# A change to a kernel

A Trainium2 kernel in raw Bass. Each change is traced through the code before it is run; then its result is given, and at the end why.

## The inputs

The reference program's inputs, by name, type and shape:

~~~text
L0_attn_x: float32 [4, 1024, 128]
L0_attn_Wq: float32 [128, 128]
L0_attn_bq: float32 [128]
L0_attn_Wk: float32 [128, 128]
L0_attn_bk: float32 [128]
L0_attn_Wv: float32 [128, 128]
L0_attn_bv: float32 [128]
L0_attn_Wo: float32 [128, 128]
L0_attn_bo: float32 [128]
L0_attn_beta: float32 [16]
L0_attn_t: float32 [16]
L0_attn_ln_w: float32 [128]
L0_attn_ln_b: float32 [128]
L0_ffn_gate_w: float32 [128, 8]
L0_ffn_gate_b: float32 [8]
L0_ffn_expert_w: float32 [8, 128, 128]
L0_ffn_expert_b: float32 [8, 128]
L1_attn_wq: float32 [128, 64]
L1_attn_bq: float32 [64]
L1_attn_wk: float32 [128, 64]
L1_attn_bk: float32 [64]
L1_attn_wv: float32 [128, 64]
L1_attn_bv: float32 [64]
L1_attn_wo: float32 [64, 128]
L1_attn_bo: float32 [128]
L1_ffn_Wq: float32 [128, 128]
L1_ffn_routers: float32 [255, 128]
L1_ffn_leaf_keys: float32 [256, 128]
L1_ffn_leaf_values: float32 [256, 128]
L1_ffn_Wout_w: float32 [128, 128]
L1_ffn_Wout_b: float32 [128]
~~~

## The kernel

This version passes the check below. Parts that the changes do not touch are left out, as marked.

~~~python
from contextlib import ExitStack
import concourse.bass as bass
from concourse import mybir
F32 = mybir.dt.float32
BF16 = mybir.dt.bfloat16
I32 = mybir.dt.int32
ALU = mybir.AluOpType
ACT = mybir.ActivationFunctionType
AX = mybir.AxisListType
P = 128
B, N, D = 4, 1024, 128
TB = N // P
NT = B * TB
H, DH = 16, 8
NH = B * H
# ... lines 16 to 18 left out
E = 8
THRESHOLD = 0.1
DA = 64
DEPTH = 8
LEAVES = 2 ** DEPTH
NODES = LEAVES - 1
MASKED = -100000000000.0
PARTS = 3
TERMS = PARTS * PARTS * DH
MROW = 96
SIGMA_ROWS = 96
SLOTS = 3
# ... lines 31 to 41 left out
LOOPS = (NH - 1) // SLOTS - 1
COLS = DH + 1
PAIRS = [(kind, half) for kind in range(2) for half in range(2)]
def build(nc, a, out):
    with ExitStack() as ctx:
        def sb(name, shape, dt=F32):
            return ctx.enter_context(nc.sbuf_tensor(name, shape, dt))
# ... lines 49 to 51 left out
        w["ident"] = sb("ident", [P, P])
        w["x"] = sb("x_res", [P, NT, D])
        w["wt"] = sb("wt", [P, 4, D])
        w["bq"] = sb("bq_col", [P, 1])
        w["bk"] = sb("bk_col", [P, 1])
        w["bv"] = sb("bv_rows", [P, D])
# ... lines 58 to 60 left out
        w["f"] = sb("f_heads", [P, NH, TB, DH])
        w["bo"] = sb("bo_rows", [P, D])
        w["ln_w"] = sb("ln_w_rows", [P, D])
        w["ln_b"] = sb("ln_b_rows", [P, D])
        w["gate"] = sb("gate", [P, E])
        w["gate_b"] = sb("gate_b_rows", [P, E])
        w["experts"] = sb("experts", [P, E, D])
        w["expert_b"] = sb("expert_b", [E, D])
        w["qkv1"] = sb("qkv1", [P, 3, DA])
        w["b1"] = sb("b1_cols", [DA, 2])
        w["bv1"] = sb("bv1_rows", [P, DA])
        w["wo1"] = sb("wo1", [DA, D])
        w["bo1"] = sb("bo1_rows", [P, D])
        w["causal"] = sb("causal", [P, P])
        w["router"] = sb("router", [P, NODES])
        w["leaf"] = sb("leaf", [P, 2, D])
        w["bout"] = sb("bout_rows", [P, D])
        w["q_parts"] = dram("q_parts", [NH, PARTS, DH, N], BF16)
# ... lines 79 to 86 stand in the diff
        descend_tree(nc, w, out)
def alone(eng, passed):
    eng.sem_inc(passed, 1)
def known(value):
    return isinstance(value, int)
# ... lines 92 to 94 left out
def rounds(eng, parts):
    leads = [lead for lead, _ in parts]
    first, last = -max(leads), B - 1 - min(leads)
# ... lines 98 to 101 left out
    with eng.Fori(-min(leads), B - max(leads)) as r:
        for lead, part in parts:
            part(r + lead if lead else r)
    for r in range(B - max(leads), last + 1):
        for lead, part in parts:
            if r + lead < B:
                part(r + lead)
# ... lines 109 to 121 stand in the diff
        ident_ready = ctx.enter_context(nc.semaphore("ident_ready"))
        turned_ready = ctx.enter_context(nc.semaphore("turned_ready"))
# ... lines 124 to 130 stand in the diff
            for i, name in enumerate(("Wq", "Wk", "Wv", "Wo")):
                sp.dma_start(raw[:, i, :], a[f"L0_attn_{name}"]).then_inc(loaded, 16)
            for key in ("bq", "bk"):
                sp.dma_start(w[key][:, :], a[f"L0_attn_{key}"].rearrange("(p o) -> p o", o=1)).then_inc(loaded, 16)
            sp.dma_start(w["bv"][:, :], a["L0_attn_bv"].partition_broadcast(P)).then_inc(loaded, 16)
            sp.dma_start(bt[:, 0, :], a["L0_attn_beta"].partition_broadcast(P)).then_inc(loaded, 16)
            sp.dma_start(bt[:, 1, :], a["L0_attn_t"].partition_broadcast(P)).then_inc(loaded, 16)
# ... lines 138 to 166 stand in the diff
            pool.wait_ge(const_ready, 1)
            pool.affine_select(out=w["ident"][:, :], in_=w["ident"][:, :], compare_op=ALU.not_equal, fill=1.0,
                               base=0, pattern=[[-1, P]], channel_multiplier=1).then_inc(ident_ready, 1)
            pool.memset(w["eps"][:, :], EPS)
            pool.memset(w["causal"][:, :], 0.0).then_inc(const_ready, 1)
            pool.wait_ge(const_ready, 2)
            pool.affine_select(out=w["causal"][:, :], in_=w["causal"][:, :], compare_op=ALU.is_ge,
# ... lines 174 to 197 stand in the diff
            dve.tensor_scalar(bt[:, 0, :], bt[:, 0, :], float(DH) ** 0.5, None, ALU.mult).then_inc(shape_step, 1)
            dve.wait_ge(shape_step, 1)
            dve.tensor_tensor(bt[:, 1, :], bt[:, 0, :], bt[:, 1, :], ALU.mult).then_inc(shape_step, 1)
            dve.wait_ge(shape_step, 2)
            dve.tensor_tensor(bt[:, 2, :], bt[:, 0, :], bt[:, 0, :], ALU.mult).then_inc(shape_step, 1)
            dve.tensor_tensor(bt[:, 3, :], bt[:, 1, :], bt[:, 1, :], ALU.mult).then_inc(shape_step, 1)
            dve.wait_ge(shape_step, 4)
            for b in range(B):
                dve.tensor_scalar(w["shape"][:, b * H:(b + 1) * H, 0], bt[:, 0, :], 2.0, None, ALU.mult)
# ... lines 207 to 220 stand in the diff
            return ctx.enter_context(nc.sbuf_tensor(name, shape, dt))
        def sem(name):
            return ctx.enter_context(nc.semaphore(name))
        stats = sb("stats", [P, TB, 6])
        mv = sb("mean_var", [P, TB, 2])
        rstd = sb("rstd", [P, TB])
        lnv = sb("ln_var", [P, TB])
        h = sb("h", [P, TB, D])
        ht = sb("h_turned", [P, N])
        qk = sb("qk", [P, 2, N])
        rest = sb("rest", [P, 2, N])
        parts = sb("parts", [P, 2, PARTS, N], BF16)
        pt = ctx.enter_context(nc.psum_tensor("ps_turn", [P, 2, HALF], F32))
        pq = ctx.enter_context(nc.psum_tensor("ps_qk", [P, 2, 2, HALF], F32))
        pv = ctx.enter_context(nc.psum_tensor("ps_v", [P, 2, HALF], F32))
# ... lines 236 to 247 left out
        stored = sem("stored")
        x_done = sem("x_done")
        n_stores = 2 * PARTS
        block = ctx.enter_context(nc.Block())
        @block.vector
        def _(dve):
            def normalise(b):
                for t in range(TB):
                    dve.bn_stats(stats[:, t, :], w["x"][:, bass.ds(b * TB + t, 1), :].rearrange("p o d -> p (o d)"))\
# ... lines 257 to 267 left out
                for t in range(TB):
                    dve.tensor_scalar(h[:, t, :], w["x"][:, bass.ds(b * TB + t, 1), :].rearrange("p o d -> p (o d)"),
                                      mv[:, t, 0:1], rstd[:, t:t + 1], ALU.subtract, ALU.mult).then_inc(h_ready, 1)
            def split(b):
                for g in range(2):
                    wait(dve, v_ready, b * TB + (g + 1) * 4)
                    dst = w["v"][:, bass.ds(b * H, H), 4 * g:4 * g + 4, 0:DH].rearrange("p h t d -> p t h d")
                    dve.tensor_tensor(dst, pv[:, g, :].rearrange("p (t h d) -> p t h d", t=4, h=H),
                                      w["bv"][:, :].rearrange("p (h d) -> p h d", h=H).unsqueeze(1)
                                      .to_broadcast([P, 4, H, DH]), ALU.add).then_inc(v_done, 1)
                wait(dve, stored, b * (16 * n_stores))
# ... lines 279 to 289 left out
        @block.scalar
        def _(act):
            act.preload_act_table_set("natural_log_exp_and_others")
            with act.Fori(0, B) as b:
                act.wait_ge(mv_ready, b * TB + TB)
                act.activation(lnv[:, :], mv[:, :, 1], ACT.Ln, bias=w["eps"][:, 0:1]).then_inc(ln_ready, 1)
                act.wait_ge(ln_ready, b + 1)
                act.wait_ge(h_ready, b * TB)
                act.activation(rstd[:, :], lnv[:, :], ACT.Exp, scale=-0.5).then_inc(rstd_ready, 1)
                act.wait_ge(proj_ready, b * 4)
                act.wait_ge(v_ready, b * TB)
                for g in range(2):
                    act.wait_ge(turned, b * TB + 4 * (g + 1))
                    act.activation(ht[:, g * HALF:(g + 1) * HALF], pt[:, g, :], ACT.Copy).then_inc(ht_ready, 1)
                act.wait_ge(split_step, b * 10)
                for s in range(2):
                    for g in range(2):
                        act.wait_ge(proj_ready, b * 4 + (2 * s + g + 1))
                        act.activation(qk[:, s, g * HALF:(g + 1) * HALF], pq[:, s, g, :], ACT.Identity,
                                       bias=w["bq" if s == 0 else "bk"][:, 0:1]).then_inc(qk_ready, 1)
        @block.tensor
        def _(pe):
            with pe.Fori(0, B) as b:
                pe.wait_ge(ht_ready, b * 2)
                for t in range(TB):
                    pe.wait_ge(h_ready, b * TB + (t + 1))
                    pe.transpose(pt[:, t // 4, (t % 4) * P:(t % 4 + 1) * P], h[:, t, :], w["ident"][:, :])\
                      .then_inc(turned, 1)
                pe.wait_ge(ht_ready, b * 2 + 2)
                pe.wait_ge(qk_ready, b * 4)
                for s in range(2):
                    for g in range(2):
                        pe.matmul(pq[:, s, g, :], w["wt"][:, s, :], ht[:, g * HALF:(g + 1) * HALF],
                                  start=True, stop=True).then_inc(proj_ready, 1)
                pe.wait_ge(v_done, b * 2)
                for t in range(TB):
                    pe.matmul(pv[:, t // 4, (t % 4) * P:(t % 4 + 1) * P], ht[:, t * P:(t + 1) * P], w["wt"][:, 2, :],
                              start=True, stop=True).then_inc(v_ready, 1)
        @block.gpsimd
        def _(pool):
            with pool.Fori(0, B) as b:
                pool.wait_ge(h_ready, b * TB + TB)
                xs = w["x"][:, bass.ds(b * TB, TB), :].rearrange("p t d -> p (t d)")
# ... lines 333 to 344 stand in the diff
            return ctx.enter_context(nc.sbuf_tensor(name, shape, dt))
        def ps(name, shape, dt=F32):
# ... lines 347 to 354 stand in the diff
        mag = sb("magnitudes", [P, MAG_RING, N])
        run = sb("running_max", [P, SLOTS, N])
        grown = sb("grown", [P, GROWN_RING, N - VEC_COLS])
        sig = sb("sigma_weights", [P, SIG_RING, N])
        rowmax = sb("row_max", [P, TB])
        mrow = sb("max_rows", [TB, 2, P], BF16)
        sums = sb("sums", [P, HALF])
        rden = sb("rden", [P, 4, 4])
        quotient = sb("quotient", [P, 4, 2, DH])
        ps_tau = ps("ps_tau", [P, 2, 2, HALF])
# ... lines 365 to 372 stand in the diff
        grown_ready = sem("grown_ready")
        sqv_ready, sqp_ready = sem("vector_squares_ready"), sem("pool_squares_ready")
        ln_done, sig_done = sem("logs_ready"), sem("sigma_weights_ready")
        misc_ready, misc_done = sem("misc_ready"), sem("misc_read")
        mrow_ready, mrow_loaded = sem("mrow_ready"), sem("mrow_loaded")
        pv_done, sums_ready = sem("pv_done"), sem("sums_ready")
        acc_set, norm_step = sem("acc_set"), sem("norm_step")
        LOADED = 16 * (PARTS + 1)
        def misc_before(s):
            return 0 if isinstance(s, int) and s <= 1 else s * 4 - 5
        def stages(eng, stage):
            for s in range(SLOTS):
                stage(s, s, 0)
            with eng.Fori(0, LOOPS) as i:
                for k in range(SLOTS, 2 * SLOTS):
                    stage(i * SLOTS + k, k % SLOTS, i + k // SLOTS)
            for s in range((LOOPS + 1) * SLOTS, NH + 2):
                stage(s, s % SLOTS, s // SLOTS)
        def at(s, low, high):
            return not known(s) or low <= s <= high
        def tau_tile(s, slot, j):
            back = 1 if j >= TAU_SHIFT else 2
            if not at(s, back, NH - 1 + back):
                return None
            tile = (j - TAU_SHIFT) % TB
            return s - back, (slot - back) % SLOTS, tile, s * TB + (tile - back * TB)
# ... lines 399 to 412 stand in the diff
                wait(sp, misc_done, misc_uses)
                sp.dma_start(qop[MROW + 1:MROW + 2, slot, :], mrow[:, 1, :]).then_inc(mrow_loaded, 16)
            def stage(s, slot, turn):
                if at(s, 1, NH):
                    rows(s - 1, (slot - 1) % SLOTS, misc_before(s) + 3)
# ... lines 418 to 427 stand in the diff
            def turn_running(slot, half, before):
                wait(pe, misc_done, before)
                for t in range(4):
                    q = half * HALF + t * P
                    mm = pe.transpose(ps_misc[:, t * P:(t + 1) * P], run[:, slot, q:q + P], w["ident"][:, :])
                mm.then_inc(misc_ready, 1)
            def turn_maxima(before):
                pe.wait_ge(misc_done, before)
                pe.transpose(ps_misc[0:TB, 0:P], rowmax[:, :], w["ident"][:, :]).then_inc(misc_ready, 1)
            def turn_sums(v, before):
                pe.wait_ge(sums_ready, v + 1)
                pe.wait_ge(misc_done, before)
                for t in range(4):
                    mm = pe.transpose(ps_misc[:, t * P:(t + 1) * P], sums[:, t * P:(t + 1) * P], w["ident"][:, :])
                mm.then_inc(misc_ready, 1)
            def weigh(v, slot, j):
# ... lines 444 to 454 left out
                for q, (kind, half) in enumerate(PAIRS):
                    if kind in kinds:
                        tile = slot * TB + j
                        weights = tau[:, (tile - TB) % TAU_RING] if kind == 0 else sig[:, tile % SIG_RING]
                        mm = pe.matmul(ps_acc[32 * q:32 * q + COLS, :], vop[:, (slot - 1 + kind) % SLOTS, j, :],
# ... lines 460 to 462 left out
            def stage(s, slot, turn):
                before = misc_before(s)
                for j in range(TB):
                    keys = slice(j * P, (j + 1) * P)
                    def sigma_scores(half):
                        wait(pe, run_ready, s * (2 * TB) + (2 * j - 1 + half))
                        pe.matmul(ps_sig[:, half, :], kop[0:SIGMA_ROWS, slot, keys],
                                  qop[0:SIGMA_ROWS, slot, half * HALF:(half + 1) * HALF],
                                  start=True, stop=True).then_inc(sig_ready, 1)
                    if at(s, 0, NH - 1):
                        if j == 0:
                            pe.wait_ge(ops_loaded[slot], turn * LOADED + LOADED)
# ... lines 475 to 477 left out
                    if j == 0 and at(s, 1, NH):
                        turn_running((slot - 1) % SLOTS, 0, before)
                    if tile := tau_tile(s, slot, j):
# ... lines 481 to 484 left out
                        for half in range(2):
                            mm = pe.matmul(ps_tau[:, of % 2, half, :], kop[:, head_slot, of * P:(of + 1) * P],
                                           qop[:, head_slot, half * HALF:(half + 1) * HALF], start=True, stop=True)
# ... lines 488 to 490 left out
                    if j < PV_LAG:
                        if at(s, 1, NH + 1):
                            weigh(s - 1, (slot - 1) % SLOTS, j - PV_LAG + TB)
                    elif at(s, 0, NH):
                        weigh(s, slot, j - PV_LAG)
                    if at(s, 1, NH):
                        if j == 0:
                            turn_running((slot - 1) % SLOTS, 1, before + 1)
# ... lines 499 to 504 left out
        @block.vector
        def _(dve):
# ... lines 507 to 519 left out
            def result(n):
                return w["f"][:, bass.ds(n, 1), :, :].rearrange("p o (f t) d -> p t (o f) d", f=2)
            def over(g):
                return rden[:, :, g:g + 2].unsqueeze(3).to_broadcast([P, 4, 2, DH])
            def invert(v, before):
                dve.wait_ge(misc_ready, before + 1)
                wait(dve, norm_step, v * 2)
                dve.reciprocal(rden[:, :, :], turned[:, :, :, DH]).then_inc(norm_step, 1)
            def divide(v):
                dve.wait_ge(norm_step, v * 2 + 1)
                if at(v, 0, NH - 1):
                    dve.tensor_tensor(result(v), turned[:, :, 2:4, 0:DH], over(2), ALU.mult)
                dve.tensor_tensor(quotient[:, :, :, :], turned[:, :, 0:2, 0:DH] if at(v, 1, NH)
                                  else turned[:, :, 2:4, 0:DH], over(0) if at(v, 1, NH) else over(2),
# ... lines 534 to 593 left out
        @block.scalar
        def _(act):
# ... lines 596 to 606 left out
            def stage(s, slot, turn):
                for j in range(TB):
# ... lines 609 to 611 left out
                    if tile := tau_tile(s, slot, j):
# ... lines 613 to 615 left out
                        act.activation(tau[:, (head_slot * TB + of) % TAU_RING, :],
                                       ps_tau[:, of % 2, :, :].rearrange("p h q -> p (h q)"),
                                       ACT.Exp, scale=float(DH) ** -0.5).then_inc(tau_done, 1)
                    if j % CHUNK == 1:
# ... lines 620 to 623 left out
                        elif at(s, 1, NH):
                            chunk(s - 1, (slot - 1) % SLOTS, c + TB // CHUNK)
# ... lines 626 to 628 left out
        @block.gpsimd
        def _(pool):
            def copy_shape(n, slot):
                pool.tensor_copy(shape[:, slot, :], w["shape"][:, bass.ds(n, 1), :].rearrange("p o c -> p (o c)"))\
                    .then_inc(head_copied, 1)
            def grow(s, slot, j):
# ... lines 635 to 638 left out
                u = mag[:, tile % MAG_RING, VEC_COLS:N]
                pool.tensor_scalar(grown[:, tile % GROWN_RING, :], u, 1.0, shape[:, slot, 0:1], ALU.mult, ALU.add)\
                    .then_inc(grown_ready, 1)
            def stage(s, slot, turn):
                if not at(s, 0, NH - 1):
                    return
                for j in range(TB):
                    tile = slot * TB + j
                    if j == 2:
# ... lines 648 to 650 left out
                        pool.tensor_copy(vop[:, slot, :, :], w["v"][:, bass.ds(s, 1), :, :]
                                         .rearrange("p o t c -> p (o t) c")).then_inc(head_copied, 1)
                        if at(s, 0, NH - 2):
                            copy_shape(s + 1, (slot + 1) % SLOTS)
                    if j + 1 < TB:
                        grow(s, slot, j + 1)
                    elif at(s, 0, NH - 2):
                        pool.wait_ge(head_copied, s * 2 + 3)
                        grow(s + 1, (slot + 1) % SLOTS, 0)
                    wait(pool, pv_done, s * TB + (j - SIG_RING + 1))
                    pool.wait_ge(grown_ready, s * TB + (j + 1))
# ... lines 662 to 672 stand in the diff
            stages(pool, stage)
def take_stats(dve, tile_of, stats, mv, stats_ready, mv_ready, before, passed):
    for t in range(TB):
        dve.bn_stats(stats[:, t, :], tile_of(t)).then_inc(stats_ready, 1)
    dve.wait_ge(stats_ready, before + TB)
# ... lines 678 to 685 left out
def four(rows):
    return rows[:, :].unsqueeze(1).to_broadcast([P, 4, rows.shape[-1]])
def mix_experts(nc, w):
    with ExitStack() as ctx:
        def sb(name, shape, dt=F32):
            return ctx.enter_context(nc.sbuf_tensor(name, shape, dt))
        def sem(name):
            return ctx.enter_context(nc.semaphore(name))
        f = sb("f_tile", [P, TB, H, DH])
        turned_sb = sb("turned_sb", [P, 2, N])
        y = sb("y", [P, TB, D])
        yn = sb("y_normed", [P, TB, D])
        z = sb("z", [P, TB, D])
# ... lines 699 to 710 left out
        weight_t = sb("gate_weight_t", [E, N])
        ps_t = ctx.enter_context(nc.psum_tensor("ps_mt", [P, 2, HALF], F32))
        ps_y = ctx.enter_context(nc.psum_tensor("ps_my", [P, 2, HALF], F32))
        ps_e = ctx.enter_context(nc.psum_tensor("ps_me", [P, 2, 2, HALF], F32))
# ... lines 715 to 724 left out
        block = ctx.enter_context(nc.Block())
        def xt(b, t):
            return w["x"][:, bass.ds(b * TB + t, 1), :].rearrange("p o d -> p (o d)")
        @block.scalar
        def _(act):
            def take_weights(b):
                wait(act, bias_ready, b * TB)
                for g in range(2):
                    act.wait_ge(turned, b * 3 * TB + (2 * TB + 4 * (g + 1)))
                    act.activation(weight_t[:, g * HALF:(g + 1) * HALF], ps_t[0:E, g, :], ACT.Copy)\
                       .then_inc(turned_read, 1)
            def take_turned(b, use, read, before):
                for g in range(2):
                    act.wait_ge(turned, b * 3 * TB + (use * TB + 4 * (g + 1)))
                    wait(act, read, before)
                    act.activation(turned_sb[:, use, g * HALF:(g + 1) * HALF], ps_t[:, g, :], ACT.Copy)\
                       .then_inc(turned_read, 1)
            def normal_and_gate(b):
                wait(act, turned, b * 3 * TB)
                alone(act, w["act_passed"])
                act.activation(f[:, :, :, :].rearrange("p t h d -> p h t d"), w["f"][:, bass.ds(b * H, H), :, :],
                               ACT.Copy).then_inc(f_copied, 1)
                take_turned(b, 0, y_ready, b * TB)
                take_rstd(act, w, mv[:, 0], lnv[:, 0], rstd[:, 0], mv_ready[0], ln_ready[0], rstd_ready[0], b)
                take_rstd(act, w, mv[:, 1], lnv[:, 1], rstd[:, 1], mv_ready[1], ln_ready[1], rstd_ready[1], b)
                take_turned(b, 1, e_ready, b * 2 * TB)
                act.wait_ge(gate_step, b * GATE + 3)
                act.activation(prob[:, :, :], lg[:, :, :], ACT.Exp).then_inc(exp_ready, 1)
            act.preload_act_table_set("natural_log_exp_and_others")
            rounds(act, [(0, take_weights), (1, normal_and_gate)])
        @block.tensor
        def _(pe):
            def project(b):
                pe.wait_ge(f_copied, b + 1)
                wait(pe, turned_read, b * 6)
                for t in range(TB):
                    pe.transpose(ps_t[:, t // 4, (t % 4) * P:(t % 4 + 1) * P], f[:, t].rearrange("p h d -> p (h d)"),
                                 w["ident"][:, :]).then_inc(turned, 1)
# ... lines 763 to 767 left out
            def gate(b):
                for t in range(TB):
                    pe.wait_ge(z_ready, b * TB + (t + 1))
                    pe.transpose(ps_t[:, t // 4, (t % 4) * P:(t % 4 + 1) * P], z[:, t, :], w["ident"][:, :])\
# ... lines 772 to 774 left out
                for t in range(TB):
                    pe.matmul(ps_y[:, 0, t * E:(t + 1) * E], turned_sb[:, 1, t * P:(t + 1) * P], w["gate"][:, :],
                              start=True, stop=True).then_inc(gate_ready, 1)
            def experts(pair):
                def part(b):
                    for half in range(2):
                        wait(pe, e_step, b * TB * E + max(0, 2 * E * (pair - 1) + E * (half + 1)))
                        for t in (2 * pair, 2 * pair + 1):
                            pe.matmul(ps_e[:, t % 2, half, :], turned_sb[:, 1, t * P:(t + 1) * P],
                                      w["experts"][:, 4 * half:4 * half + 4, :], start=True, stop=True).then_inc(e_ready, 1)
                return part
            def biases(b):
                pe.wait_ge(gate_step, b * GATE + GATE)
                for t in range(TB):
                    pe.transpose(ps_t[0:E, t // 4, (t % 4) * P:(t % 4 + 1) * P], weight[:, t, :], w["ident"][:, :])\
                      .then_inc(turned, 1)
                pe.wait_ge(turned_read, b * 6 + 6)
                for t in range(TB):
                    pe.matmul(ps_y[:, t // 4, (t % 4) * P:(t % 4 + 1) * P], weight_t[:, t * P:(t + 1) * P],
                              w["expert_b"][:, :], start=True, stop=True).then_inc(bias_ready, 1)
            rounds(pe, [(0, experts(0)), (0, biases), (1, project), (0, experts(1)), (0, experts(2)),
                        (0, experts(3)), (1, gate)])
        @block.gpsimd
        def _(pool):
            with pool.Fori(0, B) as b:
                for g in range(2):
                    xs = w["x"][:, bass.ds(b * TB + 4 * g, 4), :]
                    pool.tensor_tensor(xs, xs, four(w["ln_b"]), ALU.add).then_inc(x_biased, 1)
        @block.vector
        def _(dve):
            def project(b):
                wait(dve, yn_ready, b * (TB + 1))
                for g in range(2):
                    dve.wait_ge(y_ready, b * TB + 4 * (g + 1))
                    dve.tensor_tensor(y[:, 4 * g:4 * g + 4, :], ps_y[:, g, :].rearrange("p (t d) -> p t d", t=4),
                                      four(w["bo"]), ALU.add).then_inc(y_biased, 1)
                dve.wait_ge(y_biased, b * 2 + 2)
                take_stats(dve, lambda t: y[:, t, :], stats[:, 0], mv[:, 0], stats_ready[0], mv_ready[0], b * TB, w["dve_passed"])
            def mix(b):
# ... lines 814 to 819 left out
                for g in range(2):
                    ins = dve.tensor_tensor(yn[:, 4 * g:4 * g + 4, :], yn[:, 4 * g:4 * g + 4, :], four(w["ln_w"]), ALU.mult)
# ... lines 822 to 824 left out
                xs = w["x"][:, bass.ds(b * TB, TB), :].rearrange("p t d -> p (t d)")
# ... lines 826 to 835 left out
            def gate(b):
# ... lines 837 to 841 left out
                def each(v):
                    return v.unsqueeze(2).to_broadcast([P, TB, E])
                dve.wait_ge(gate_ready, b * TB + TB)
                then(dve.tensor_tensor(lg[:, :, :], ps_y[:, 0, 0:TB * E].rearrange("p (t e) -> p t e", t=TB),
                                       w["gate_b"][:, :].unsqueeze(1).to_broadcast([P, TB, E]), ALU.add))
# ... lines 847 to 860 left out
            def experts(pair):
                def part(b):
                    done = 2 * E * pair
                    if pair == 1:
                        dve.wait_ge(bias_added, b * 2 + 2)
                    for e in range(E):
                        for t in (2 * pair, 2 * pair + 1):
                            if e > 0:
                                dve.wait_ge(e_step, b * TB * E + (done - 1))
                            if e % 4 == 0:
                                dve.wait_ge(e_ready, b * 2 * TB + (4 * pair + 2 * (e // 4) + t % 2 + 1))
                            dve.scalar_tensor_tensor(out=xt(b, t), in0=ps_e[:, t % 2, e // 4, (e % 4) * D:(e % 4 + 1) * D],
                                                     scalar=weight[:, t, e:e + 1], in1=xt(b, t),
                                                     op0=ALU.mult, op1=ALU.add).then_inc(e_step, 1)
                            done += 1
                return part
            def biases(b):
                dve.wait_ge(e_step, b * TB * E + 2 * E)
                for g in range(2):
                    dve.wait_ge(bias_ready, b * TB + 4 * (g + 1))
                    xs = w["x"][:, bass.ds(b * TB + 4 * g, 4), :]
                    dve.tensor_tensor(xs, xs, ps_y[:, g, :].rearrange("p (t d) -> p t d", t=4), ALU.add)\
                       .then_inc(bias_added, 1)
            rounds(dve, [(0, experts(0)), (0, biases), (1, project), (0, experts(1)), (1, mix), (0, experts(2)),
                         (1, normalise), (0, experts(3)), (1, gate)])
def attend_causal(nc, w):
    with ExitStack() as ctx:
        def sb(name, shape, dt=F32):
            return ctx.enter_context(nc.sbuf_tensor(name, shape, dt))
        def ps(name, shape, dt=F32):
            return ctx.enter_context(nc.psum_tensor(name, shape, dt))
        def sem(name):
            return ctx.enter_context(nc.semaphore(name))
# ... lines 894 to 918 left out
        block = ctx.enter_context(nc.Block())
# ... lines 920 to 922 left out
        def _(dve):
# ... lines 924 to 938 left out
            def add(b, i):
                dve.wait_ge(x_biased, b * 2 + (1 if i < 4 else 2))
                dve.wait_ge(add_ready, b * TB + (i + 1))
                dve.tensor_tensor(xt(b, i), xt(b, i), ps_x[:, 0:D], ALU.add).then_inc(x_done, 1)
# ... lines 943 to 965 left out
            def begin(b):
                dve.wait_ge(v_ready, b * TB + TB)
                dve.tensor_tensor(v[:, :, :], ps_x[:, :].rearrange("p (t d) -> p t d", t=TB),
                                  w["bv1"][:, :].unsqueeze(1).to_broadcast([P, TB, DA]), ALU.add).then_inc(v_done, 1)
# ... lines 970 to 981 left out
        def _(act):
            def mixed_half(b, i):
                act.wait_ge(m_turned, b * TB + (i + 1))
                act.activation(mixed_t[:, i % 2, :], ps_x[0:DA, P:2 * P], ACT.Copy).then_inc(m_copied, 1)
            def steps(b, tiles):
                for i in tiles:
                    act.wait_ge(max_step, b * 2 * TB + (2 * i + 2))
                    act.activation(prob[:, i % 2, 0:(i + 1) * P],
                                   ps_s[:, i % 2, :, :].rearrange("p f k -> p (f k)")[:, 0:(i + 1) * P], ACT.Exp,
                                   bias=shift[:, i:i + 1], scale=float(DA) ** -0.5, accum_out=total[:, i:i + 1])\
                       .then_inc(exp_ready, 1)
                    if i >= 2:
                        mixed_half(b, i - 2)
            def begin(b):
                for g in range(2):
                    act.wait_ge(turned, b * TB + 4 * (g + 1))
                    act.activation(zt[:, g * HALF:(g + 1) * HALF], ps_t[:, g, :], ACT.Copy).then_inc(zt_ready, 1)
                for s in range(2):
                    for g in range(2):
                        act.wait_ge(proj_ready, b * 4 + (2 * s + g + 1))
                        act.activation(qk[:, s, g * HALF:(g + 1) * HALF], ps_s[0:DA, s, g, :], ACT.Identity,
                                       bias=w["b1"][:, s:s + 1]).then_inc(qk_ready, 1)
                steps(b, range(EARLY))
            def rstd_of(b):
                take_rstd(act, w, mv, lnv, rstd, mv_ready, ln_ready, rstd_ready, b)
            def end(b):
                steps(b, range(EARLY, TB))
                mixed_half(b, TB - 2)
                mixed_half(b, TB - 1)
            act.preload_act_table_set("natural_log_exp_and_others")
            rounds(act, [(0, begin), (1, rstd_of), (0, end)])
        @block.gpsimd
        def _(pool):
            with pool.Fori(0, B) as b:
                pool.wait_ge(z_ready, b * TB + TB)
                for g in range(2):
                    xs = w["x"][:, bass.ds(b * TB + 4 * g, 4), :]
                    pool.tensor_tensor(xs, xs, four(w["bo1"]), ALU.add).then_inc(x_biased, 1)
        @block.tensor
        def _(pe):
            with pe.Fori(0, B) as b:
# ... lines 1023 to 1065 left out
                def turn_mixed(i):
# ... lines 1067 to 1069 left out
                    pe.transpose(ps_x[0:DA, P:2 * P], mixed[:, i % 2, :], w["ident"][:, :]).then_inc(m_turned, 1)
# ... lines 1071 to 1090 left out
def descend_tree(nc, w, out):
    with ExitStack() as ctx:
        def sb(name, shape, dt=F32):
            return ctx.enter_context(nc.sbuf_tensor(name, shape, dt))
        def ps(name, shape, dt=F32):
            return ctx.enter_context(nc.psum_tensor(name, shape, dt))
        def sem(name):
            return ctx.enter_context(nc.semaphore(name))
# ... lines 1099 to 1113 left out
        add_ready, x_biased, x_done, stored = sem("d_add"), sem("d_x_biased"), sem("d_x_done"), sem("d_stored")
        block = ctx.enter_context(nc.Block())
# ... lines 1116 to 1119 left out
        def _(dve):
# ... lines 1121 to 1153 left out
        def _(act):
            def branch(b):
                take_rstd(act, w, mv, lnv, rstd, mv_ready, ln_ready, rstd_ready, b)
                for g in range(2):
                    act.wait_ge(turned, b * TB + 4 * (g + 1))
                    act.activation(zt[:, g * HALF:(g + 1) * HALF], ps_t[:, g, :], ACT.Copy).then_inc(zt_ready, 1)
                for g in range(4):
                    act.wait_ge(logit_ready, b * TB + 2 * (g + 1))
                    alone(act, w["act_passed"])
                    act.activation(right[:, bass.ds(b, 1), 2 * g:2 * g + 2, 0:NODES].rearrange("p o t n -> p (o t) n"),
                                   ps_g[:, g % 2, :].rearrange("p (t n) -> p t n", t=2)[:, :, 0:NODES], ACT.Sigmoid)\
                       .then_inc(right_ready, 1)
            def take_leaves(b):
                for g in range(4):
                    act.wait_ge(leaf_turned, b * 4 + (g + 1))
                    act.activation(reach_t[:, 2 * g:2 * g + 2, :, :].rearrange("p t i d -> p (t i d)"),
                                   ps_l[:, g % 2, :], ACT.Copy).then_inc(leaf_copied, 1)
            rounds(act, [(1, branch), (0, take_leaves)])
        @block.gpsimd
        def _(pool):
            with pool.Fori(0, B) as b:
                pool.wait_ge(z_ready, b * TB + TB)
                for g in range(2):
                    xs = w["x"][:, bass.ds(b * TB + 4 * g, 4), :]
                    pool.tensor_tensor(xs, xs, four(w["bout"]), ALU.add).then_inc(x_biased, 1)
        @block.tensor
        def _(pe):
# ... lines 1181 to 1193 left out
            def leaves(b):
# ... lines 1195 to 1212 left out
        def _(sp):
            with sp.Fori(0, B) as b:
                sp.wait_ge(x_done, b * 2 + 2)
                sp.dma_start(out[bass.ds(b, 1)].rearrange("o (t p) d -> p (o t) d", p=P),
                             w["x"][:, bass.ds(b * TB, TB), :]).then_inc(stored, 16)
            sp.wait_ge(stored, 16 * B)
# ... lines 1219 to 1236 left out
~~~

## The check

Each version is built for the chip and then run in the instruction-level simulator with its race detector on. The run must end, and the outputs must be finite and agree with the reference within bounds. A version can fail by a data race, a semaphore race, a deadlock, NaN or inf, wrong values, a read of memory that it has not written, or a refusal by the build. The simulator fills memory that was never written with NaN and refuses most reads of bytes that still belong to an earlier tile. The race detector takes semaphore waits and drains, with what follows from them, as order. Queue order serves between TensorE's matmuls and transposes, except in the row-tile case below; on another engine it does not order a compute instruction's write after an earlier compute instruction's read, whatever the distance. It also counts as data races, when nothing orders them, two engines on one PSUM bank and 32-partition quadrant, reads included; two matmuls from different row tiles of one tiling mode into one bank and quadrant; and two Pool instructions in which different Q7 cores both read or both write the same 16 partitions, the cores being counted from each operand's start partition. A wait on an engine's compute instruction covers its earlier compute instructions. Most reads of SBUF or PSUM bytes last written under another tensor's name are refused, padding included.

## Change 1, to the kernel above

~~~diff
--- before.py
+++ after.py
@@ -79,8 +79,14 @@
         w["k_parts"] = dram("k_parts", [NH, PARTS, DH, N], BF16)
         for engine in ("dve", "pool", "sp", "pe", "act"):
             w[f"{engine}_passed"] = ctx.enter_context(nc.semaphore(f"{engine}_passed"))
+        w["qop"] = sb("q_operand", [P, SLOTS, N], BF16)
+        w["kop"] = sb("k_operand", [P, SLOTS, N], BF16)
+        w["ops_loaded"] = [ctx.enter_context(nc.semaphore(f"ops_loaded{slot}")) for slot in range(SLOTS)]
+        w["later_loaded"] = ctx.enter_context(nc.semaphore("later_loaded"))
+        w["tree_raw"] = sb("tree_raw", [P, 6, D])
         load_weights(nc, a, w)
         project_heads(nc, a, w)
+        prepare_tree(nc, w)
         attend_heads(nc, a, w)
         mix_experts(nc, w)
         attend_causal(nc, w)
@@ -109,13 +115,6 @@
 def load_weights(nc, a, w):
     with ExitStack() as ctx:
         raw = ctx.enter_context(nc.sbuf_tensor("raw_w", [P, 4, D], F32))
-        tree = ctx.enter_context(nc.sbuf_tensor("raw_tree", [P, 6, D], F32))
-        tree_t = ctx.enter_context(nc.sbuf_tensor("tree_t", [P, 5, D], F32))
-        turned_tree = ctx.enter_context(nc.psum_tensor("turned_tree", [P, 2, 4, D], F32))
-        made = ctx.enter_context(nc.psum_tensor("made", [P, 2, 512], F32))
-        tree_ready = ctx.enter_context(nc.semaphore("tree_ready"))
-        made_ready = ctx.enter_context(nc.semaphore("made_ready"))
-        loaded2 = ctx.enter_context(nc.semaphore("loaded2"))
         bt = ctx.enter_context(nc.sbuf_tensor("beta_t", [P, 4, H], F32))
         turned = ctx.enter_context(nc.psum_tensor("turned_w", [P, 4, D], F32))
         loaded = ctx.enter_context(nc.semaphore("loaded"))
@@ -124,7 +123,6 @@
         shape_step = ctx.enter_context(nc.semaphore("shape_step"))
         const_ready = ctx.enter_context(nc.semaphore("const_ready"))
         n_loads = 9 + B
-        n_loads2 = 22
         block = ctx.enter_context(nc.Block())
         @block.sync
         def _(sp):
@@ -138,29 +136,6 @@
             for b in range(B):
                 sp.dma_start(w["x"][:, b * TB:(b + 1) * TB, :],
                              a["L0_attn_x"][b].rearrange("(t p) d -> p t d", p=P)).then_inc(loaded, 16)
-        @block.scalar
-        def _(act):
-            def rows_of(name):
-                return a[name].partition_broadcast(P)
-            def column(name):
-                return a[name].rearrange("(p o) -> p o", o=1)
-            routers, leaves = a["L1_ffn_routers"], a["L1_ffn_leaf_values"]
-            for dst, src in (
-                (tree[:, 0, :], routers[0:P, :]), (tree[0:NODES - P, 1, :], routers[P:NODES, :]),
-                (tree[:, 2, :], leaves[0:P, :]), (tree[:, 3, :], leaves[P:LEAVES, :]),
-                (tree[:, 4, :], a["L1_ffn_Wout_w"]), (tree[:, 5, :], a["L1_ffn_Wq"]),
-                (w["bo"][:, :], rows_of("L0_attn_bo")), (w["ln_w"][:, :], rows_of("L0_attn_ln_w")),
-                (w["ln_b"][:, :], rows_of("L0_attn_ln_b")), (w["gate"][:, :], a["L0_ffn_gate_w"]),
-                (w["gate_b"][:, :], rows_of("L0_ffn_gate_b")),
-                (w["experts"][:, :, :], a["L0_ffn_expert_w"].rearrange("e i o -> i e o")),
-                (w["expert_b"][:, :], a["L0_ffn_expert_b"]),
-                (w["qkv1"][:, 0, :], a["L1_attn_wq"]), (w["qkv1"][:, 1, :], a["L1_attn_wk"]),
-                (w["qkv1"][:, 2, :], a["L1_attn_wv"]),
-                (w["b1"][:, 0:1], column("L1_attn_bq")), (w["b1"][:, 1:2], column("L1_attn_bk")),
-                (w["bv1"][:, :], rows_of("L1_attn_bv")), (w["wo1"][:, :], a["L1_attn_wo"]),
-                (w["bo1"][:, :], rows_of("L1_attn_bo")), (w["bout"][:, :], rows_of("L1_ffn_Wout_b")),
-            ):
-                act.dma_start(dst, src).then_inc(loaded2, 16)
         @block.gpsimd
         def _(pool):
             pool.memset(w["ident"][:, :], 0.0).then_inc(const_ready, 1)
@@ -174,24 +149,16 @@
                                fill=MASKED * float(DA) ** 0.5, base=0, pattern=[[-1, P]], channel_multiplier=1)\
                 .then_inc(const_ready, 1)
             pool.memset(w["v"][:, :, :, DH:COLS], 2.0)
+            pool.memset(w["qop"][64:P, :, :], 0.0)
+            pool.memset(w["kop"][64:P, :, :], 0.0).then_inc(const_ready, 1)
+            pool.wait_ge(const_ready, 4)
+            pool.memset(w["kop"][MROW:MROW + 2, :, :], 1.0)
         @block.tensor
         def _(pe):
             pe.wait_ge(ident_ready, 1)
             pe.wait_ge(loaded, 16 * n_loads)
             for i in range(4):
                 pe.transpose(turned[:, i, :], raw[:, i, :], w["ident"][:, :]).then_inc(turned_ready, 1)
-            pe.wait_ge(loaded2, 16 * n_loads2)
-            for i in range(5):
-                rows = NODES - P if i == 1 else P
-                pe.transpose(turned_tree[:, i // 4, i % 4, 0:rows], tree[0:rows, i, :], w["ident"][0:rows, 0:rows])\
-                  .then_inc(turned_ready, 1)
-            pe.wait_ge(tree_ready, 2)
-            pe.matmul(made[:, 0, 0:NODES], tree[:, 5, :],
-                      tree_t[:, 0:2, :].rearrange("p i d -> p (i d)")[:, 0:NODES], start=True, stop=True)\
-              .then_inc(made_ready, 1)
-            for i in range(2):
-                pe.matmul(made[:, 1, i * D:(i + 1) * D], tree_t[:, 2 + i, :], tree_t[:, 4, :], start=True, stop=True)\
-                  .then_inc(made_ready, 1)
         @block.vector
         def _(dve):
             dve.wait_ge(loaded, 16 * n_loads)
@@ -207,14 +174,38 @@
                 dve.tensor_tensor(w["shape"][:, b * H:(b + 1) * H, 1], bt[:, 2, :], bt[:, 3, :], ALU.add)
             dve.wait_ge(turned_ready, 4)
             dve.tensor_copy(w["wt"][:, :, :], turned[:, :, :])
-            dve.wait_ge(turned_ready, 9)
-            dve.tensor_copy(tree_t[:, 0:4, :].rearrange("p i d -> p (i d)")[:, 0:NODES],
-                            turned_tree[:, 0, :, :].rearrange("p i d -> p (i d)")[:, 0:NODES])
-            dve.tensor_copy(tree_t[:, 2:4, :], turned_tree[:, 0, 2:4, :]).then_inc(tree_ready, 1)
-            dve.tensor_copy(tree_t[:, 4, :], turned_tree[:, 1, 0, :]).then_inc(tree_ready, 1)
-            dve.wait_ge(made_ready, 3)
-            dve.tensor_copy(w["router"][:, :], made[:, 0, 0:NODES])
-            dve.tensor_copy(w["leaf"][:, :, :].rearrange("p i d -> p (i d)"), made[:, 1, 0:2 * D])
+LATER = 22
+def load_later(sp, a, w):
+    tree = w["tree_raw"]
+    def rows_of(name):
+        return a[name].partition_broadcast(P)
+    def column(name):
+        return a[name].rearrange("(p o) -> p o", o=1)
+    routers, leaves = a["L1_ffn_routers"], a["L1_ffn_leaf_values"]
+    for dst, src in (
+        (tree[:, 0, :], routers[0:P, :]), (tree[0:NODES - P, 1, :], routers[P:NODES, :]),
+        (tree[:, 2, :], leaves[0:P, :]), (tree[:, 3, :], leaves[P:LEAVES, :]),
+        (tree[:, 4, :], a["L1_ffn_Wout_w"]), (tree[:, 5, :], a["L1_ffn_Wq"]),
+        (w["bo"][:, :], rows_of("L0_attn_bo")), (w["ln_w"][:, :], rows_of("L0_attn_ln_w")),
+        (w["ln_b"][:, :], rows_of("L0_attn_ln_b")), (w["gate"][:, :], a["L0_ffn_gate_w"]),
+        (w["gate_b"][:, :], rows_of("L0_ffn_gate_b")),
+        (w["experts"][:, :, :], a["L0_ffn_expert_w"].rearrange("e i o -> i e o")),
+        (w["expert_b"][:, :], a["L0_ffn_expert_b"]),
+        (w["qkv1"][:, 0, :], a["L1_attn_wq"]), (w["qkv1"][:, 1, :], a["L1_attn_wk"]),
+        (w["qkv1"][:, 2, :], a["L1_attn_wv"]),
+        (w["b1"][:, 0:1], column("L1_attn_bq")), (w["b1"][:, 1:2], column("L1_attn_bk")),
+        (w["bv1"][:, :], rows_of("L1_attn_bv")), (w["wo1"][:, :], a["L1_attn_wo"]),
+        (w["bo1"][:, :], rows_of("L1_attn_bo")), (w["bout"][:, :], rows_of("L1_ffn_Wout_b")),
+    ):
+        sp.dma_start(dst, src).then_inc(w["later_loaded"], 16)
+def load_operands(sp, w, n, slot):
+    qop, kop, done = w["qop"], w["kop"], w["ops_loaded"][slot]
+    for i in range(PARTS):
+        sp.dma_start(qop[i * PARTS * DH:(i + 1) * PARTS * DH, slot, :],
+                     w["q_parts"][bass.ds(n, 1), i].to_broadcast([PARTS, DH, N])).then_inc(done, 16)
+    sp.dma_start(kop[0:TERMS, slot, :],
+                 w["k_parts"][bass.ds(n, 1)].rearrange("o j d t -> (o j d) t").unsqueeze(0)
+                 .to_broadcast([PARTS, PARTS * DH, N])).then_inc(done, 16)
 def project_heads(nc, a, w):
     with ExitStack() as ctx:
         def sb(name, shape, dt=F32):
@@ -333,12 +324,53 @@
                 pool.tensor_tensor(xs, xs, h[:, :, :].rearrange("p t d -> p (t d)"), ALU.add).then_inc(x_done, 1)
         @block.sync
         def _(sp):
-            with sp.Fori(0, B) as b:
+            def store(b):
                 for s, scratch in enumerate((w["q_parts"], w["k_parts"])):
                     sp.wait_ge(split_step, b * 10 + 5 * (s + 1))
                     for i in range(PARTS):
                         sp.dma_start(scratch[bass.ds(b * H, H), i], parts[:, s, i, :]).then_inc(stored, 16)
+            load_later(sp, a, w)
+            store(0)
+            sp.wait_ge(stored, 16 * n_stores)
+            for n in range(SLOTS):
+                load_operands(sp, w, n, n)
+            with sp.Fori(1, B) as b:
+                store(b)
             sp.wait_ge(stored, 16 * n_stores * B)
+def prepare_tree(nc, w):
+    with ExitStack() as ctx:
+        tree = w["tree_raw"]
+        tree_t = ctx.enter_context(nc.sbuf_tensor("tree_t", [P, 5, D], F32))
+        turned_tree = ctx.enter_context(nc.psum_tensor("turned_tree", [P, 2, 4, D], F32))
+        made = ctx.enter_context(nc.psum_tensor("made", [P, 2, 512], F32))
+        turned_ready = ctx.enter_context(nc.semaphore("tree_turned"))
+        tree_ready = ctx.enter_context(nc.semaphore("tree_ready"))
+        made_ready = ctx.enter_context(nc.semaphore("made_ready"))
+        block = ctx.enter_context(nc.Block())
+        @block.tensor
+        def _(pe):
+            pe.wait_ge(w["later_loaded"], 16 * LATER)
+            for i in range(5):
+                rows = NODES - P if i == 1 else P
+                pe.transpose(turned_tree[:, i // 4, i % 4, 0:rows], tree[0:rows, i, :], w["ident"][0:rows, 0:rows])\
+                  .then_inc(turned_ready, 1)
+            pe.wait_ge(tree_ready, 2)
+            pe.matmul(made[:, 0, 0:NODES], tree[:, 5, :],
+                      tree_t[:, 0:2, :].rearrange("p i d -> p (i d)")[:, 0:NODES], start=True, stop=True)\
+              .then_inc(made_ready, 1)
+            for i in range(2):
+                pe.matmul(made[:, 1, i * D:(i + 1) * D], tree_t[:, 2 + i, :], tree_t[:, 4, :], start=True, stop=True)\
+                  .then_inc(made_ready, 1)
+        @block.vector
+        def _(dve):
+            dve.wait_ge(turned_ready, 5)
+            dve.tensor_copy(tree_t[:, 0:4, :].rearrange("p i d -> p (i d)")[:, 0:NODES],
+                            turned_tree[:, 0, :, :].rearrange("p i d -> p (i d)")[:, 0:NODES])
+            dve.tensor_copy(tree_t[:, 2:4, :], turned_tree[:, 0, 2:4, :]).then_inc(tree_ready, 1)
+            dve.tensor_copy(tree_t[:, 4, :], turned_tree[:, 1, 0, :]).then_inc(tree_ready, 1)
+            dve.wait_ge(made_ready, 3)
+            dve.tensor_copy(w["router"][:, :], made[:, 0, 0:NODES])
+            dve.tensor_copy(w["leaf"][:, :, :].rearrange("p i d -> p (i d)"), made[:, 1, 0:2 * D])
 def attend_heads(nc, a, w):
     with ExitStack() as ctx:
         def sb(name, shape, dt=F32):
@@ -347,8 +379,7 @@
             return ctx.enter_context(nc.psum_tensor(name, shape, dt))
         def sem(name):
             return ctx.enter_context(nc.semaphore(name))
-        qop = sb("q_operand", [P, SLOTS, N], BF16)
-        kop = sb("k_operand", [P, SLOTS, N], BF16)
+        qop, kop, ops_loaded = w["qop"], w["kop"], w["ops_loaded"]
         vop = sb("v_operand", [P, SLOTS, TB, COLS])
         shape = sb("shape_operand", [P, SLOTS, 2])
         tau = sb("tau_weights", [P, TAU_RING, N])
@@ -365,8 +396,6 @@
         ps_sig = ps("ps_sig", [P, 2, HALF])
         ps_misc = ps("ps_misc", [P, HALF])
         ps_acc = ps("ps_acc", [P, HALF])
-        idle_rows_ready = sem("idle_rows_ready")
-        ops_loaded = [sem(f"ops_loaded{slot}") for slot in range(SLOTS)]
         head_copied = sem("head_copied")
         tau_ready, tau_done = sem("tau_scores_ready"), sem("tau_weights_ready")
         sig_ready, mag_ready, run_ready = sem("sig_scores_ready"), sem("magnitudes_ready"), sem("running_max_ready")
@@ -399,14 +428,6 @@
         block = ctx.enter_context(nc.Block())
         @block.sync
         def _(sp):
-            def load(n, slot):
-                for i in range(PARTS):
-                    sp.dma_start(qop[i * PARTS * DH:(i + 1) * PARTS * DH, slot, :],
-                                 w["q_parts"][bass.ds(n, 1), i].to_broadcast([PARTS, DH, N]))\
-                      .then_inc(ops_loaded[slot], 16)
-                sp.dma_start(kop[0:TERMS, slot, :],
-                             w["k_parts"][bass.ds(n, 1)].rearrange("o j d t -> (o j d) t").unsqueeze(0)
-                             .to_broadcast([PARTS, PARTS * DH, N])).then_inc(ops_loaded[slot], 16)
             def rows(n, slot, misc_uses):
                 wait(sp, mrow_ready, n + 1)
                 sp.dma_start(qop[MROW:MROW + 1, slot, :], mrow[:, 0, :]).then_inc(mrow_loaded, 16)
@@ -418,10 +439,7 @@
                 if at(s, 2, NH - 2):
                     wait(sp, tau_ready, s * TB - TB)
                     alone(sp, w["sp_passed"])
-                    load(s + 1, (slot + 1) % SLOTS)
-            sp.wait_ge(idle_rows_ready, 3)
-            for n in range(SLOTS):
-                load(n, n)
+                    load_operands(sp, w, s + 1, (slot + 1) % SLOTS)
             stages(sp, stage)
         @block.tensor
         def _(pe):
@@ -662,11 +680,6 @@
                     u = mag[:, tile % MAG_RING, VEC_COLS:N]
                     pool.tensor_tensor(sig[:, tile % SIG_RING, VEC_COLS:N], u, grown[:, tile % GROWN_RING, :], ALU.mult)\
                         .then_inc(sqp_ready, 1)
-            pool.memset(qop[:, :, :], 0.0).then_inc(idle_rows_ready, 1)
-            pool.memset(kop[:, :, :], 0.0).then_inc(idle_rows_ready, 1)
-            pool.wait_ge(idle_rows_ready, 2)
-            pool.memset(kop[MROW:MROW + 2, :, :], 1.0).then_inc(idle_rows_ready, 1)
-            pool.wait_ge(idle_rows_ready, 3)
             copy_shape(0, 0)
             pool.wait_ge(head_copied, 1)
             grow(0, 0, 0)
~~~

### Trace

1. Hunks in order.
- build: `qop`, `kop` ([P, 3, 1024] bf16), `ops_loaded[0..2]`, `later_loaded` and `tree_raw` move to kernel scope; `prepare_tree` is called after `project_heads`.
- load_weights: tree buffers, `turned_tree`, `made`, `tree_ready`, `made_ready`, `loaded2` removed.
- `n_loads2` removed.
- The 22 ScalarE-queue DMAs removed.
- Pool gains memsets of `qop[64:P]`, `kop[64:P]`, a wait `const_ready` 4, and a memset of `kop[96:98]`; PE tree work removed.
- DVE tree copies removed; `load_later` and `load_operands` added.
- project_heads SP: `load_later`, `store(0)`, a wait, three `load_operands`, then `Fori(1, B)`.
- `prepare_tree`: new block with the tree work.
- attend_heads: uses the shared `qop`, `kop`, `ops_loaded`; `idle_rows_ready`, `load`, the SP prologue and the Pool memsets removed.

2. Count of `const_ready`. `ident` memset gives 1, `causal` memset 2, the causal `affine_select` 3, the `kop[64:P]` memset 4. The wait for 4 is met only by that last increment. It orders the 1.0 write on `kop[96:98]` after the 0.0 write on the same rows, and covers the earlier `qop` memset. All increments come from Pool in one stream, so the values are unambiguous.

3. Are the rows of `qop` and `kop` all written before the first read? TERMS = 3·3·8 = 72. `load_operands` writes `qop` rows 0–23, 24–47, 48–71 and `kop[0:72]` per slot. Memsets write 64–127 for all slots. Union: 0–127. The prologue loads slots 0, 1, 2. `sigma_scores` reads rows 0:96 after `ops_loaded[slot]`; the tau matmul reads all 128 rows. Rows 64–71 are zeroed in the load_weights block and then overwritten by DMA in the project_heads block, the right order given the block end between them. No unwritten row remains, and the names `q_operand`, `k_operand` are the same for writer and reader.

4. Pool neighbours: which Q7 cores write which partitions? The new sequence is:
`pool.memset(w["v"][:, :, :, DH:COLS], 2.0)`; `pool.memset(w["qop"][64:P, :, :], 0.0)`; `pool.memset(w["kop"][64:P, :, :], 0.0).then_inc(const_ready, 1)`.
The check counts cores from each operand's start partition. The `v` memset covers partitions 0–127 (`v` is read elsewhere as `w["v"][:, ...]` into a [P, ...] operand) starting at 0, so core k writes 16k..16k+15: partitions 64–79 by core 4, up to 112–127 by core 7. The `qop` memset starts at 64, so core 0 writes 64–79, core 1 80–95, core 2 96–111, core 3 112–127. Different cores write the same 16 partitions in two Pool instructions.

5. Is anything ordering these two? The `v` memset carries no `then_inc`. The last Pool wait before the `qop` memset is `pool.wait_ge(const_ready, 2)`, which precedes the causal `affine_select` and the `v` memset. So neither of those full-width writes is covered when the `qop` memset issues. The Trainium skill, page "GPSIMD Engine Reference", states that consecutive Pool instructions are no barrier between cores: each core starts the next instruction when its own share is done, and where an instruction reads partitions that a different core wrote in the preceding one, the page says to put a wait on the producer's semaphore between them. The check's rule names partitions, not bytes, so different tensors do not exempt the pair. This is a race as the detector defines it, present on every schedule since no wait lies between.

6. Did the removed code have this pattern? There `qop[:, :, :]` and `kop[:, :, :]` were memset from partition 0, the same core mapping as all neighbours. The one offset write, `kop[MROW:MROW + 2]`, stood between `wait_ge(idle_rows_ready, 2)` and `wait_ge(idle_rows_ready, 3)`. The second wait fenced it from `copy_shape(0, 0)`, a different tensor, which fits the partition-wide reading of the rule. The new offset memsets have no fence before them.

7. The other Pool pairs. `qop[64:P]` and `kop[64:P]` both start at 64, same cores, no conflict. `kop[96:98]` starts at 96 (core 0 on 96–111) and follows the wait for 4, which covers everything earlier. It is the last Pool instruction of the block; the next Pool work is in another block.

8. SP order in project_heads. `n_stores` = 6. `store(0)` waits `split_step` 5 and 10 and adds 6·16 = 96. `wait_ge(stored, 96)` can only be met by batch 0, since batch 1 stores issue later on SP. The loads of heads 0, 1, 2 read `q_parts`/`k_parts` rows of batch 0 (heads 0–15), landed by then. Stores for b = 1..3 write heads 16–63, disjoint from those reads. The final wait is 384 = 96·4. DVE's `wait(dve, stored, b * 96)` keeps its values: 96 at b = 1, 288 at b = 3.

9. `ops_loaded` across blocks. Each `load_operands` adds 4·16 = 64 = LOADED. PE at s = 0, 1, 2 waits `0 * 64 + 64`; at s = 3, turn 1, waits 128, supplied by the load issued at SP stage 2. At s = 63, slot 0, turn 21, waits 1408 = 22 loads (heads 0, 3, …, 63). The semaphores are allocated at kernel scope, so the counts carry over. No wait sits between issue and use in project_heads, but nothing touches `qop`/`kop` there; attend's `rows` DMAs write rows 96, 97, disjoint from 0–71.

10. `later_loaded`. The tuple list has 22 pairs; PE waits 352, the full count. `turned_ready` now starts at 0, so 5 replaces 9. `tree_ready` 2 and `made_ready` 3 are unchanged. Consumers such as `bo`, `gate`, `qkv1` are in later blocks, after PE's wait. Whether project_heads' left-out lines read any of them is not shown; the printed lines use `wt`, `bq`, `bk`, `bv`, `eps`, loaded earlier.

11. PSUM in prepare_tree: `turned_tree` 2 banks, `made` 2 banks, with project_heads' six released. DVE reads `turned_tree` after all five transposes and `made` after all three matmuls, so no bank is shared in time. `tree_t` rows read by the matmuls are written by the three copies, covered by `tree_ready` 2.

12. SBUF. attend_heads holds `tree_raw` in addition, 6·128·4 = 3072 bytes per partition; later phases hold 12288 + 3072 more. The ring sizes are left out, so the total cannot be formed.

13. Removed waits. `sp.wait_ge(idle_rows_ready, 3)` ordered loads after memsets; now a block end does. Pool's `idle_rows_ready` waits go with their memsets, and attend's Pool starts with `copy_shape(0, 0)` at partition 0.

14. Weighing. Counts, coverage and DMA order close. The fault found is steps 4–5: `pool.memset(w["qop"][64:P, :, :], 0.0)` directly after the unfenced full-width `v` memset, in the first block, so it is met before anything else at run time. A build refusal for 3 KiB more SBUF is possible but not shown. The forecast is a data race between Q7 cores on partitions 64–127.

Verdict before the run: it fails with a data race (chance of passing: 14 in 100).

### Result

The version failed with a data race.

~~~text
RaceCondition: Serialization hazard (Pool instruction with Q7 core 4 writing SBUF partitions 64-79 then Pool instruction with Q7 core 0 writing SBUF partitions 64-79): the earlier instruction is Pool instruction #11 and engine Pool is only synchronized with Pool instructions through #9 when the current instruction issues; two Q7 cores both reading, or both writing, the same 16 SBUF partitions at the same time can corrupt data and hang the Pool engine (seen on trn2 hardware). Make the Pool engine wait for the earlier instruction's completion before it issues the current one.
Earlier instruction:
I-78 :  PL Memset out=[dt.float32@v_heads_set+8:[[4608, 128], [9, 512]]] mode=Const constant=1073741824 
Current instruction:
I-79 :  PL Memset out=[dt.bfloat16@q_operand_set+196608:[[3072, 64], [1, 3072]]] mode=Const constant=0 
~~~

## Trying a fix

Steps 4 and 5 found it: instruction #11, I-78, is the `v` memset with core 4 on partitions 64-79, and I-79 is the `qop[64:P]` memset with core 0 there. #9 is the `causal` memset, the last one that a wait covered.

~~~diff
--- before.py
+++ after.py
@@ -149,8 +149,9 @@
                                fill=MASKED * float(DA) ** 0.5, base=0, pattern=[[-1, P]], channel_multiplier=1)\
                 .then_inc(const_ready, 1)
-            pool.memset(w["v"][:, :, :, DH:COLS], 2.0)
+            pool.memset(w["v"][:, :, :, DH:COLS], 2.0).then_inc(const_ready, 1)
+            pool.wait_ge(const_ready, 4)
             pool.memset(w["qop"][64:P, :, :], 0.0)
             pool.memset(w["kop"][64:P, :, :], 0.0).then_inc(const_ready, 1)
-            pool.wait_ge(const_ready, 4)
+            pool.wait_ge(const_ready, 5)
             pool.memset(w["kop"][MROW:MROW + 2, :, :], 1.0)
         @block.tensor
~~~

The `v` memset now brings `const_ready` to 4, and the wait covers it and the causal `affine_select` before the `qop` memset. The `kop` memset gives 5, so the later wait moves to 5. No space is added, and the counts have one source. The remaining risk is a second fault in the early operand loads or `prepare_tree`, which the first run never reached; their printed counts close, so a pass is likely. Chance of passing: 84 in 100.

The patched version passed the check.

The run confirms the cause and both counts in the simulator; the patched version was not run on a chip. The patch cures the fault. The new wait also covers the causal `affine_select`, which by the same rule conflicted with the `qop` memset. Another cure would zero `qop` and `kop` from partition 0, since the loads rewrite rows 0-71. That #9 is the `causal` memset is inferred: the message names no instruction for #9.

## Why change 1 failed

The rule comes from the check's statement: two Pool instructions may not have different Q7 cores both read or both write the same 16 partitions unordered, cores counted from each operand's start partition. Before the change the `v` memset was the last printed Pool instruction of its block, and `qop` and `kop` were zeroed from partition 0 in a later one. The message reports corruption and a Pool hang seen on trn2; these versions were not run on a chip.

The trace in hindsight. Steps 4 and 5 decided it. Two side remarks are false, and neither bears on the verdict. Step 11 says that project_heads releases six PSUM banks, but `ps_turn`, `ps_qk` and `ps_v` take 2 + 4 + 2 = 8. The last sentence of step 6 says that the new offset memsets have no fence before them, but `pool.wait_ge(const_ready, 4)` stands before the `kop[MROW:MROW + 2]` memset, as step 7 says; only the `qop[64:P]` and `kop[64:P]` memsets have none. Step 4 inferred the width of `v` from its use, its allocation being left out; the message's 128 rows confirm it. Steps 3 and 13 assumed that a block end orders the memsets before the loads; steps 10 and 12 rested on left-out lines. The run reached the simulator, so the space doubt of steps 12 and 14 is settled, and the patched version, whose memsets stay in the same block, settles the others for the simulator.

To carry over. When a Pool instruction is added, or the start partition of its operand changes, map Q7 cores from each operand's start partition. Where different cores would both read or both write the same 16 partitions in it and in another Pool instruction, check that a wait on the earlier one's completion, or a drain, comes between, even when the tensors differ.
